# A change to a kernel

A Trainium2 kernel in raw Bass. Each change is traced through the code before it is run; then its result is given, and at the end why.

## The inputs

From the reference program:

~~~python
kernel_name = 'mk_flamingo_gated_d1_seqx_r8_a2ba96'
~~~

The reference program's inputs, by name, type and shape:

~~~text
x: float32 [4, 256, 256]
ctx_1024: float32 [4, 256, 128]
fside_BxSx2_0: float32 [4, 256, 2]
g_xattn: float32 [1]
g_ffn: float32 [1]
L0_xattn_Wq: float32 [256, 256]
L0_xattn_Wkv: float32 [128, 512]
L0_xattn_Wout: float32 [256, 256]
L0_xattn_bout: float32 [256]
L0_ffn_sw1: float32 [2, 256, 176]
L0_ffn_sb1: float32 [2, 176]
L0_ffn_sw2: float32 [2, 176, 256]
L0_ffn_sb2: float32 [2, 256]
L0_ffn_rw1: float32 [32, 256, 176]
L0_ffn_rb1: float32 [32, 176]
L0_ffn_rw2: float32 [32, 176, 256]
L0_ffn_rb2: float32 [32, 256]
L0_ffn_router_w: float32 [256, 32]
L0_ffn_router_b: float32 [32]
~~~

## The kernel

This version passes the check below. Parts that the changes do not touch are left out, as marked.

~~~python
from contextlib import ExitStack
import numpy as np
import concourse.bass as bass
from concourse import mybir
ALU = mybir.AluOpType
ACT = mybir.ActivationFunctionType
AX = mybir.AxisListType
F32 = mybir.dt.float32
F32R = mybir.dt.float32r
BF16 = mybir.dt.bfloat16
P = 128
WARM_UP, WARM_GAP = 14, 16
BANK = 512
def gated_cross_attention_moe(
    nc, x, ctx, pos, g_xattn, g_ffn, wq, wkv, wout, bout,
    sw1, sb1, sw2, sb2, rw1, rb1, rw2, rb2, router_w, router_b, out,
):
    B, N, D = x.shape
    C = ctx.shape[2]
    HD = 8
    H = D // HD
    NT = B * N // P
    TB = N // P
    KD = D // P
    GH = 4
    HR = P // GH
    NG = H // GH
    GROUPS = B * NG
    TOK = B * N
    HALF = TOK // 2
    SCALE = float(1.0 / np.sqrt(np.float32(HD)))
    EPS = 1e-5
    NS, _, HID = sw1.shape
    NE = rw1.shape[0]
    TOPK = 6
    RT = NE * HID // P
    assert RT * P == NE * HID and HALF == BANK and C == P
    SFULL, SREST = divmod(NS * HID, P)
    SHT = SFULL + 1
    TILES = SHT + RT
    SB_ROW = RT
    R_MAX = 3 * HD
    with ExitStack() as keep:
        def sb(name, shape, dt=F32, where=keep):
            return where.enter_context(nc.sbuf_tensor(name, shape, dt))
        def sem(name):
            return keep.enter_context(nc.semaphore(name))
# ... lines 48 to 50 left out
        ident = sb("ident", [P, P])
# ... lines 52 to 60 left out
        rtw_sb = sb("rtw_sb", [P, KD, NE])
        rtb_sb = sb("rtb_sb", [P, NE])
# ... lines 63 to 69 left out
        early = ExitStack()
        def sa(name, shape, dt=F32):
            return sb(name, shape, dt, early)
        wq_sb = sa("wq_sb", [P, KD, D])
# ... lines 74 to 78 left out
        trig = sa("trig", [P, 2, NT, 4])
        cos8 = sa("cos8", [P, NT, 4, 2])
        sin8 = sa("sin8", [P, NT, 4, 2])
        xn = sa("xn", [P, B, TB, D])
        xnT = sa("xnT", [P, B, TB, KD, P])
        ctxT = sa("ctxT", [P, NT, P])
        rot1 = sa("rot1", [P, TB, D])
        rot2 = sa("rot2", [P, TB, D])
        qk32 = sa("qk32", [P, 2, TB, D])
        Qx = sa("Qx", [P, NT, H, HR], F32R)
        Kx = sa("Kx", [P, NT, H, HR], F32R)
        Vx = sa("Vx", [P, NT, H, HR])
        QK = [sa(f"QK{i}", [P, 2, N], F32R) for i in range(4)]
        Kd = [sa(f"Kd{i}", [P, GH, N], F32R) for i in range(4)]
        QT = [sa(f"QT{i}", [P, N], F32R) for i in range(2)]
        nmax = [sa(f"nmax{i}", [P, TB, GH]) for i in range(2)]
        probs = [sa(f"probs{i}", [P, TB, GH, N]) for i in range(2)]
        oT = [sa(f"oT{i}", [P, N]) for i in range(2)]
        rden = [sa(f"rden{i}", [P, TB, GH]) for i in range(2)]
        early.close()
        w1h = [sb(f"w1h{i}", [P, KD, P], F32R) for i in range(3)]
        w1l = [sb(f"w1l{i}", [P, KD, P], F32R) for i in range(3)]
        w2h = [sb(f"w2h{i}", [P, D], F32R) for i in range(3)]
        w2l = [sb(f"w2l{i}", [P, D], F32R) for i in range(3)]
        hot = sb("hot", [3 * NE, NE], BF16)
        owner = sb("owner", [3 * NE, RT * P], BF16)
# ... lines 105 to 113 left out
        hl = [sb(f"hl{i}", [P, TOK], F32R) for i in range(2)]
        xT32 = sb("xT32", [P, KD, TOK])
        xTh = sb("xTh", [P, KD, TOK], F32R)
        xTl = sb("xTl", [P, KD, TOK], F32R)
        late_names = dict(lg=[P, NT, NE], pr=[P, NT, NE], gt=[P, NT, NE], eq=[P, NT, NE], sel=[P, NT, NE])
        lg, pr, gt, eq, sel = (sb(n, s) for n, s in late_names.items())
        PAD = NE // 2
        cum = [sb(f"cum{i}", [P, NT, PAD + NE]) for i in range(2)]
        top8 = sb("top8", [P, NT, 8])
        red = sb("red", [P, 4, NT])
        gates = sb("gates", [P, NT, NE + NS])
        gparts = sb("gparts", [P, NT, 3, NE], BF16)
        gTf = sb("gTf", [NE + NS, TOK])
# ... lines 127 to 129 left out
        psum = keep.enter_context(nc.psum_tensor("psum", [P, 8, BANK], F32))
        banks = [psum[:, i, :] for i in range(8)]
        x_ld = [sem(f"x_ld{b}") for b in range(B)]
        w_ld = [sem(f"w_ld{c}") for c in range(2)]
        pos_ld, ctx_ld, wq_ld, wkv_ld, gate_ld, out_w_ld, bias_ld, b2_ld = (
            sem(n) for n in ("pos_ld", "ctx_ld", "wq_ld", "wkv_ld", "gate_ld", "out_w_ld", "bias_ld", "b2_ld"))
        ws_ld = sem("ws_ld")
        warm = sem("warm")
        b1_clear, ident_ok, pads_ok, pool_step = sem("b1_clear"), sem("ident_ok"), sem("pads_ok"), sem("pool_step")
        kd_clear, v_pads_ok = sem("kd_clear"), sem("v_pads_ok")
        dve_step, act_step = sem("dve_step"), sem("act_step")
        veps_ok, root_ok = sem("veps_ok"), sem("root_ok")
        ang_ok, trig_ok, xn_ok, xT_mm, xT_ok, cT_mm, cT_ok = (
            sem(n) for n in ("ang_ok", "trig_ok", "xn_ok", "xT_mm", "xT_ok", "cT_mm", "cT_ok"))
        q_mm, kv_mm, rot_ok, qkv_read, hi_ok, lo_ok, v_ok = (
            sem(n) for n in ("q_mm", "kv_mm", "rot_ok", "qkv_read", "hi_ok", "lo_ok", "v_ok"))
        t_mm, t_ok, s_mm, s_max, mhi_ok, m_ok, t2_mm, q2_ok, st_mm, exp_ok, pv_mm, o_ok, ot_mm, rd_ok, norm_ok = (
            sem(n) for n in ("t_mm", "t_ok", "s_mm", "s_max", "mhi_ok", "m_ok", "t2_mm", "q2_ok",
                             "st_mm", "exp_ok", "pv_mm", "o_ok", "ot_mm", "rd_ok", "norm_ok"))
        kd_ld = [sem(f"kd_ld{i}") for i in range(4)]
        aT_mm, aT_ok, pj_mm, xn2_ok, x2T_mm, x2T_ok, rt_mm, lg_ok, xh_ok, xl_ok, pj_ok, xb_ok = (
            sem(n) for n in ("aT_mm", "aT_ok", "pj_mm", "xn2_ok", "x2T_mm", "x2T_ok", "rt_mm", "lg_ok", "xh_ok", "xl_ok", "pj_ok", "xb_ok"))
        b1_mm, b1_ok, sub_ok, pexp_ok, gates_ok, gparts_ok, gT_mm, gTf_ok, gT3_ok, owner_ok = (
            sem(n) for n in ("b1_mm", "b1_ok", "sub_ok", "pexp_ok", "gates_ok", "gparts_ok", "gT_mm", "gTf_ok", "gT3_ok", "owner_ok"))
        half_ok, ws_hi, ws_ok, h_mm, g_mm, relu_ok, hg_ok, hh_ok, hl_ok, y_mm, act_sync, pool_sync = (
            sem(n) for n in ("half_ok", "ws_hi", "ws_ok", "h_mm", "g_mm", "relu_ok", "hg_ok", "hh_ok", "hl_ok", "y_mm", "act_sync", "pool_sync"))
        y_done, yb_mm, res_ok, stored = (sem(n) for n in ("y_done", "yb_mm", "res_ok", "stored"))
        yT_ok = [sem(f"yT_ok{half}") for half in range(2)]
        A_CT, A_XT, A_Q, A_B1 = banks[0:2], banks[6:8], banks[0:2], banks[7]
        A_KV = [psum[:, 2:4, :], psum[:, 4:6, :]]
        S_BANK, ST_BANK, O_BANK, T_BANK, T2_BANK = banks[0:2], banks[2:5], banks[5], banks[6], banks[7]
        C_AT, C_PJ, C_XT, C_RT = banks[0:2], banks[2:6], banks[6:8] + banks[0:2], banks[2]
        Y_BANK = banks[0:4]
        H_BANK, G_BANK = banks[4:6], banks[6:8]
        E_BANK = banks[4:8]
        xf = x.rearrange("b (t p) d -> p (b t) d", p=P)
        of = out.rearrange("b (t p) d -> p (b t) d", p=P)
        def rows_to_partitions(v, n):
            return v.partition_broadcast(n)
        block = keep.enter_context(nc.Block())
        @block.sync
        def _(sp):
# ... lines 172 to 175 left out
            sp.dma_start(wout_sb[:, :, :], wout.rearrange("(k p) n -> p k n", p=P)).then_inc(out_w_ld, 16)
            sp.dma_start(rtw_sb[:, :, :], router_w.rearrange("(k p) n -> p k n", p=P)).then_inc(out_w_ld, 16)
            sp.dma_start(bout_sb[:, :], rows_to_partitions(bout, P)).then_inc(out_w_ld, 16)
            sp.dma_start(rtb_sb[:, :], rows_to_partitions(router_b, P)).then_inc(out_w_ld, 16)
            sp.dma_start(b2_sb[0:NE, :], rb2).then_inc(b2_ld, 16)
            sp.dma_start(b2_sb[NE:NE + NS, :], sb2).then_inc(b2_ld, 16)
# ... lines 182 to 200 left out
            for c in range(2):
# ... lines 202 to 204 left out
                t0, t1 = c * RT // 2, (c + 1) * RT // 2
                sp.dma_start(w2[:, t0:t1, :], w2v[:, t0:t1, :]).then_inc(w_ld[c], 16)
            for b in range(B):
                sp.wait_ge(res_ok, b + 1)
# ... lines 209 to 211 left out
        def _(pool):
            steps = [0]
            def then(ins):
                steps[0] += 1
                ins.then_inc(pool_step, 1)
                pool.wait_ge(pool_step, steps[0])
            pool.memset(b1rows[:, :], 0.0).then_inc(b1_clear, 1)
            then(pool.memset(ident[:, :], 0.0))
            then(pool.affine_select(out=ident[:, :], in_=ident[:, :], compare_op=ALU.not_equal, fill=1.0,
                                    base=0, pattern=[[-1, P]], channel_multiplier=1))
            pool.tensor_copy(ident_b[:, :], ident[:, :]).then_inc(ident_ok, 1)
            pool.memset(Qx[:, :, :, R_MAX:HR].bitcast(F32), 0.0).then_inc(pads_ok, 1)
            for i in range(4):
                last = pool.memset(Kd[i][:, :, :].bitcast(F32), 0.0)
            last.then_inc(kd_clear, 1)
            pool.memset(Vx[:, :, :, HD + 1:HR], 0.0).then_inc(v_pads_ok, 1)
            pool.memset(Vx[:, :, :, HD:HD + 1], 1.0).then_inc(v_pads_ok, 1)
            for b in range(B):
                pool.wait_ge(hi_ok, 2 * b + 1)
                rows = slice(TB * b, TB * b + TB)
                q32, k32 = (qk32[:, n].rearrange("p t (h d) -> p t h d", d=HD) for n in range(2))
                pool.tensor_tensor(Kx[:, rows, :, 2 * HD:3 * HD], k32, Kx[:, rows, :, 0:HD], ALU.subtract).then_inc(lo_ok, 1)
                pool.wait_ge(hi_ok, 2 * b + 2)
                pool.tensor_tensor(Qx[:, rows, :, HD:2 * HD], q32, Qx[:, rows, :, 0:HD], ALU.subtract).then_inc(lo_ok, 1)
            pool.wait_ge(act_step, 2)
            pool.wait_ge(out_w_ld, 64)
            then(pool.tensor_scalar(bout_sb[:, :], bout_sb[:, :], gx[:, 0:1], None, ALU.mult))
            pool.wait_ge(xn_ok, NT)
            pool.tensor_tensor(x_sb[:, :, :], x_sb[:, :, :], bout_sb[:, :].unsqueeze(1).to_broadcast([P, NT, D]),
                               ALU.add).then_inc(xb_ok, 1)
            pool.wait_ge(q_mm, B)
            pool.wait_ge(kv_mm, NT)
            pool.wait_ge(rot_ok, 2 * B)
            then(pool.memset(hot[:, :], 0.0))
            for part in range(3):
                then(pool.affine_select(out=hot[:, :], in_=hot[:, :], compare_op=ALU.not_equal, fill=1.0,
                                        base=-NE * part, pattern=[[-1, NE]], channel_multiplier=1))
            pool.tensor_copy(owner[:, :].rearrange("p (e h) -> p e h", h=HID),
                             hot[:, :].unsqueeze(2).to_broadcast([3 * NE, NE, HID])).then_inc(owner_ok, 1)
            pool.wait_ge(ws_ld, 16 * (KD + 2))
            for t in range(SHT):
# ... lines 253 to 261 left out
            def shared_low_part(u):
                t, half = u // 2, u % 2
                rows = P if t < SFULL else SREST
                cols = slice(half * HALF, (half + 1) * HALF)
                pool.wait_ge(hh_ok, u + 1)
                pool.tensor_tensor(hl[t % 2][0:rows, cols], hr[half][0:rows, :], hh[t % 2][0:rows, cols],
                                   ALU.subtract).then_inc(hl_ok, 1)
            pool.wait_ge(norm_ok, GROUPS)
            pool.memset(gates[:, :, NE:NE + NS], 1.0 / NS).then_inc(half_ok, 1)
            for b in range(B):
                cols = slice(TB * b * P, TB * (b + 1) * P)
                pool.wait_ge(xh_ok, b + 1)
                pool.tensor_tensor(xTl[:, :, cols], xT32[:, :, cols], xTh[:, :, cols], ALU.subtract).then_inc(xl_ok, 1)
            for u in range(2 * SHT):
                shared_low_part(u)
            for c in range(2):
                pool.wait_ge(w_ld[c], 16 * (KD + 1))
                with pool.Fori(c * RT // 4, (c + 1) * RT // 4) as it:
# ... lines 280 to 298 left out
        def _(act):
# ... lines 300 to 305 left out
            def square_root(n, tiles):
                act.wait_ge(veps_ok, n)
                act.activation(root[:, tiles], veps[:, tiles], ACT.Sqrt).then_inc(root_ok, 1)
            def evacuate(b):
                act.wait_ge(xT_mm, b + 1)
                act.activation(xnT[:, b], A_XT[b % 2].rearrange("p (t k q) -> p t k q", t=TB, k=KD), ACT.Copy).then_inc(xT_ok, 1)
            for c in range(2):
                act.wait_ge(cT_mm, c + 1)
                act.activation(ctxT[:, c * NT // 2:(c + 1) * NT // 2, :], A_CT[c].rearrange("p (t q) -> p t q", q=P),
                               ACT.Copy).then_inc(cT_ok, 1)
            square_root(1, slice(0, NT))
            def read_values(b):
                act.wait_ge(kv_mm, TB * (b + 1))
                for t in range(TB):
                    act.activation(Vx[:, TB * b + t, :, 0:HD], A_KV[b % 2][:, t, D:2 * D].rearrange("p (h d) -> p h d", d=HD),
                                   ACT.Copy).then_inc(v_ok, 1)
            def evacuate_t(i):
                act.wait_ge(t_mm, i + 1)
                if i >= 4:
                    act.wait_ge(s_mm, 4 * (i - 3))
                    act.wait_ge(kd_ld[i % 4], 64 * (i // 4))
                act.activation(QK[i % 4][:, :, :], T_BANK[:, :].rearrange("p (a n) -> p a n", a=2), ACT.Copy).then_inc(t_ok, 1)
            def high_parts(b):
                rows = slice(TB * b, TB * b + TB)
                q32, k32 = (qk32[:, n].rearrange("p t (h d) -> p t h d", d=HD) for n in range(2))
                act.wait_ge(rot_ok, 2 * b + 1)
                act.activation(Kx[:, rows, :, 0:HD], k32, ACT.Copy).then_inc(hi_ok, 1)
                act.activation(Kx[:, rows, :, HD:2 * HD], k32, ACT.Copy)
                act.wait_ge(rot_ok, 2 * b + 2)
                act.activation(Qx[:, rows, :, 0:HD], q32, ACT.Copy).then_inc(hi_ok, 1)
                act.activation(Qx[:, rows, :, 2 * HD:3 * HD], q32, ACT.Copy).then_inc(qkv_read, 1)
            read_values(0)
            read_values(1)
# ... lines 339 to 345 left out
            act.dma_start(w2s[0:SREST, SFULL, :], sflat2[SFULL * P:NS * HID, :]).then_inc(ws_ld, 16)
            for b in range(B):
                high_parts(b)
                if b + 2 < B:
                    read_values(b + 2)
                    evacuate(b + 2)
                if b == B - 2:
                    evacuate_t(0)
                    evacuate_t(1)
            act.wait_ge(gate_ld, 32)
            act.activation(gx[:, :], gx[:, :], ACT.Tanh).then_inc(act_step, 1)
            act.activation(gf[:, :], gf[:, :], ACT.Tanh).then_inc(act_step, 1)
            def exponentials(g, n):
                kt, hp = n // 2, n % 2
                if n == 0 and g >= 2:
                    act.wait_ge(pv_mm, 2 * (g - 1))
                act.wait_ge(st_mm, 4 * g + n + 1)
                act.activation(probs[g % 2][:, kt, 2 * hp:2 * hp + 2, :],
                               ST_BANK[(4 * g + n) % 3][:, :].rearrange("p (h q) -> p h q", h=2),
                               ACT.Exp, scale=SCALE).then_inc(exp_ok, 1)
            def step(i):
                g = i - 1
                if 0 <= g < GROUPS:
                    act.wait_ge(t2_mm, g + 1)
                    if g >= 2:
                        act.wait_ge(st_mm, 4 * (g - 1))
                    act.activation(QT[g % 2][:, :], T2_BANK[:, 0:N], ACT.Copy).then_inc(q2_ok, 1)
                if i + 2 < GROUPS:
                    evacuate_t(i + 2)
# ... lines 375 to 377 left out
                if 0 <= i - 2 < GROUPS:
                    act.wait_ge(pv_mm, 2 * (i - 1))
                    if i - 2 >= 2:
                        act.wait_ge(ot_mm, i - 3)
                    act.activation(oT[i % 2][:, :], O_BANK[:, 0:N], ACT.Copy).then_inc(o_ok, 1)
                if 0 <= g < GROUPS:
                    exponentials(g, 2)
# ... lines 385 to 388 left out
            for b in range(B):
                act.wait_ge(aT_mm, b + 1)
                act.activation(attnT[:, b], C_AT[b % 2].rearrange("p (t k q) -> p t k q", t=TB, k=KD),
                               ACT.Copy).then_inc(aT_ok, 1)
            square_root(2, slice(0, NT))
            def second_rows(b):
                act.wait_ge(x2T_mm, b + 1)
                cols = slice(TB * b * P, TB * (b + 1) * P)
                act.activation(xT32[:, :, cols].rearrange("p k (t q) -> p k t q", t=TB),
                               C_XT[b].rearrange("p (t k q) -> p k t q", t=TB, k=KD), ACT.Copy).then_inc(x2T_ok, 1)
            def second_rows_high(b):
                cols = slice(TB * b * P, TB * (b + 1) * P)
                act.wait_ge(x2T_ok, b + 1)
                act.activation(xTh[:, :, cols], xT32[:, :, cols], ACT.Copy).then_inc(xh_ok, 1)
            for b in range(B):
                second_rows(b)
            for b in range(B):
                second_rows_high(b)
            act.wait_ge(sub_ok, 1)
            act.activation(pr[:, :, :], lg[:, :, :], ACT.Exp).then_inc(pexp_ok, 1)
            act.wait_ge(b1_ok, 2)
            def relu_static(u):
                t, half = u // 2, u % 2
# ... lines 412 to 420 left out
                act.activation(hh[t % 2][0:rows, half * HALF:(half + 1) * HALF], hr[half][0:rows, :],
                               ACT.Copy).then_inc(hh_ok, 1)
            for u in range(2 * SHT):
                relu_static(u)
            for n, half in enumerate((1, 0)):
                act.wait_ge(gT_mm, n + 2)
                act.activation(gTf[:, half * HALF:(half + 1) * HALF], G_BANK[half][0:NE + NS, :],
                               ACT.Copy).then_inc(gTf_ok, 1)
            with act.Fori(0, RT // 2) as it:
                for j in range(2):
# ... lines 431 to 437 left out
            for half in range(2):
                act.wait_ge(y_done, half + 1)
                act.activation(yT[:, 0, half * HALF:(half + 1) * HALF], Y_BANK[half][:, :], ACT.Copy).then_inc(yT_ok[half], 1)
        @block.vector
        def _(dve):
            steps = [0]
            def then(ins):
                steps[0] += 1
                ins.then_inc(dve_step, 1)
                dve.wait_ge(dve_step, steps[0])
            TWO_PI = 2 * np.pi
            C1 = float(np.float32(6.28125))
            C2 = float(np.float32(TWO_PI - 6.28125))
            ROUND = float(1.5 * 2 ** 23)
            PI_BELOW = float(np.nextafter(np.float32(np.pi), np.float32(0)))
# ... lines 453 to 467 left out
            def statistics(first, n):
                for t in range(first, first + n):
                    ins = dve.bn_stats(stats[:, t, :], x_sb[:, t, :])
                return ins
            roots = [0]
            def inverse_deviation(first, n):
                rows = slice(first, first + n)
                for t in range(first, first + n):
                    ins = dve.bn_aggr(mv[:, t, :], stats[:, t, :])
                then(ins)
                dve.tensor_scalar(veps[:, rows], mv[:, rows, 1], EPS, None, ALU.add).then_inc(veps_ok, 1)
                roots[0] += 1
                dve.wait_ge(root_ok, roots[0])
                then(dve.reciprocal(rstd[:, rows], root[:, rows]))
                then(dve.tensor_tensor(newton[:, rows], rstd[:, rows], rstd[:, rows], ALU.mult))
                then(dve.tensor_tensor(newton[:, rows], newton[:, rows], veps[:, rows], ALU.mult))
                then(dve.tensor_scalar(newton[:, rows], newton[:, rows], -0.5, 1.5, ALU.mult, ALU.add))
                then(dve.tensor_tensor(rstd[:, rows], rstd[:, rows], newton[:, rows], ALU.mult))
            def normalise_rows(b, dst, done):
                for t in range(TB):
                    n = TB * b + t
                    dve.tensor_scalar(dst[:, t, :], x_sb[:, n, :], mv[:, n, 0:1], rstd[:, n:n + 1],
                                      ALU.subtract, ALU.mult).then_inc(done, 1)
            def rotate(b, n, psum):
                rows = slice(TB * b, TB * b + TB)
                c8, s8 = (v[:, rows].rearrange("p t f c -> p t (f c)").unsqueeze(2).to_broadcast([P, TB, H, 8])
                          for v in (cos8, sin8))
                src = psum.rearrange("p t (h d) -> p t h d", d=HD)
                t1, t2 = (v[:, :, :].rearrange("p t (h d) -> p t h d", d=HD) for v in (rot1, rot2))
                before = 2 * b + (1 - n)
                if before:
                    dve.wait_ge(rot_ok, before)
                dve.tensor_tensor(t1, src, c8, ALU.mult)
                then(dve.tensor_tensor(t2, src, s8, ALU.mult))
                pairs = [v.rearrange("p t (m c) -> p (t m) c", c=2) for v in (rot1[:, :, :], rot2[:, :, :], qk32[:, n])]
                if b:
                    dve.wait_ge(qkv_read, b)
                    dve.wait_ge(lo_ok, 2 * b)
                dve.tensor_tensor(pairs[2][:, :, 0], pairs[0][:, :, 0], pairs[1][:, :, 1], ALU.add)
                dve.tensor_tensor(pairs[2][:, :, 1], pairs[0][:, :, 1], pairs[1][:, :, 0], ALU.add).then_inc(rot_ok, 1)
            for b in range(B):
                dve.wait_ge(x_ld[b], 16)
# ... lines 510 to 514 left out
            dve.wait_ge(trig_ok, 1)
            dve.tensor_copy(cos8[:, :, :, :], trig[:, 1].unsqueeze(3).to_broadcast([P, NT, 4, 2]))
            dve.tensor_copy(sin8[:, :, :, 0], trig[:, 0])
            then(dve.tensor_scalar(sin8[:, :, :, 1], trig[:, 0], -1.0, None, ALU.mult))
            for b in range(B):
                dve.wait_ge(v_ok, TB * (b + 1))
                rotate(b, 1, A_KV[b % 2][:, :, 0:D])
                dve.wait_ge(q_mm, b + 1)
                rotate(b, 0, A_Q[b % 2].rearrange("p (t n) -> p t n", t=TB))
            dve.wait_ge(b1_mm, 1)
            dve.tensor_copy(b1cols[:, :], A_B1[:, 0:TILES]).then_inc(b1_ok, 1)
            dve.tensor_scalar(b1half[:, :], A_B1[:, SB_ROW:TILES], 1.0 / NS, None, ALU.mult).then_inc(b1_ok, 1)
            def row_max(i, n):
                qt, hp = n // 2, n % 2
                if n == 0 and i >= 2:
                    dve.wait_ge(m_ok, i - 1)
                dve.wait_ge(s_mm, 4 * i + n + 1)
                dve.tensor_reduce(nmax[i % 2][:, qt, 2 * hp:2 * hp + 2],
                                  S_BANK[n % 2][:, :].rearrange("p (h k) -> p h k", h=2),
                                  AX.X, ALU.max, negate=True).then_inc(s_max, 1)
            def normalise(i):
                b, g = i // NG, i % NG
                o = T2_BANK[:, 0:TB * P].rearrange("p (t h c) -> p t h c", t=TB, h=GH)
                if i >= 2:
                    dve.wait_ge(norm_ok, i - 1)
                dve.wait_ge(ot_mm, i + 1)
                dve.reciprocal(rden[i % 2][:, :, :], o[:, :, :, HD]).then_inc(rd_ok, 1)
                dve.wait_ge(rd_ok, i + 1)
                dst = attn[:, TB * b:TB * b + TB, GH * HD * g:GH * HD * (g + 1)].rearrange("p t (h d) -> p t h d", d=HD)
                dve.tensor_tensor(dst, o[:, :, :, 0:HD],
                                  rden[i % 2][:, :, :].unsqueeze(3).to_broadcast([P, TB, GH, HD]),
                                  ALU.mult).then_inc(norm_ok, 1)
            for i in range(GROUPS + 3):
                if i < GROUPS:
# ... lines 549 to 562 left out
            dve.wait_ge(act_step, 2)
            dve.wait_ge(xb_ok, 1)
            for s in range(B + 1):
                if s < B:
                    rows = slice(TB * s, TB * s + TB)
                    dve.wait_ge(pj_mm, s + 1)
                    dve.scalar_tensor_tensor(out=x_sb[:, rows, :], in0=C_PJ[s].rearrange("p (t n) -> p t n", t=TB),
                                             scalar=gx[:, 0:1], in1=x_sb[:, rows, :],
                                             op0=ALU.mult, op1=ALU.add).then_inc(pj_ok, 1)
                if s:
                    dve.wait_ge(pj_ok, s)
                    ins = statistics(TB * (s - 1), TB)
            then(ins)
            inverse_deviation(0, NT)
            for b in range(B):
                normalise_rows(b, xn2[:, b], xn2_ok)
            dve.wait_ge(rt_mm, 1)
            dve.tensor_tensor(lg[:, :, :], C_RT[:, 0:NT * NE].rearrange("p (t e) -> p t e", t=NT),
                              rtb_sb[:, :].unsqueeze(1).to_broadcast([P, NT, NE]), ALU.add).then_inc(lg_ok, 1)
            def per_expert(v):
                return v.unsqueeze(2).to_broadcast([P, NT, NE])
            dve.wait_ge(lg_ok, 1)
            then(dve.tensor_reduce(red[:, 0], lg[:, :, :], AX.X, ALU.max))
            dve.tensor_tensor(lg[:, :, :], lg[:, :, :], per_expert(red[:, 0]), ALU.subtract).then_inc(sub_ok, 1)
            for c in cum:
                dve.memset(c[:, :, 0:PAD], 0.0)
            dve.wait_ge(pexp_ok, 1)
            then(dve.tensor_reduce(red[:, 1], pr[:, :, :], AX.X, ALU.add))
# ... lines 591 to 621 left out
            with dve.Fori(0, RT // 2) as it:
                for j in range(2):
                    for half in range(2):
# ... lines 625 to 630 left out
                        dve.wait_ge(relu_ok, u + 1)
                        dve.tensor_tensor(hg[half][:, :], hr[half][:, :], G_BANK[half][:, :], ALU.mult).then_inc(hg_ok, 1)
                        dve.wait_ge(y_mm, it * 2 + (tt - 1))
                        dve.wait_ge(hg_ok, r + 1)
                        dve.tensor_copy(hh[tt % 2][:, cols], hg[half][:, :]).then_inc(hh_ok, 1)
                        dve.wait_ge(hh_ok, u + 1)
                        dve.tensor_tensor(hl[tt % 2][:, cols], hg[half][:, :], hh[tt % 2][:, cols],
                                          ALU.subtract).then_inc(hl_ok, 1)
            def second_half_rows(half):
                dve.wait_ge(y_done, half + 1)
                dve.tensor_copy(yT[:, 1, half * HALF:(half + 1) * HALF], Y_BANK[2 + half][:, :]).then_inc(yT_ok[half], 1)
            second_half_rows(0)
            second_half_rows(1)
            for b in range(B):
                rows = slice(TB * b, TB * b + TB)
                dve.wait_ge(yb_mm, b + 1)
                dve.scalar_tensor_tensor(out=res[:, rows, :], in0=E_BANK[b].rearrange("p (t n) -> p t n", t=TB),
                                         scalar=gf[:, 0:1], in1=x_sb[:, rows, :],
                                         op0=ALU.mult, op1=ALU.add).then_inc(res_ok, 1)
        @block.tensor
        def _(pe):
            pe.wait_ge(ident_ok, 1)
            def keep_warm(n, bank, count):
                for _ in range(n):
                    ins = pe.matmul(bank[:, 0:P], ident[:, :], ident[:, :], start=True, stop=True)
                ins.then_inc(warm, 1)
                pe.wait_ge(warm, count)
            keep_warm(WARM_UP, A_B1, 1)
            pe.wait_ge(ctx_ld, 16)
# ... lines 660 to 663 left out
            def transposed_rows(b):
                pe.wait_ge(xn_ok, TB * (b + 1))
                if b >= 2:
                    pe.wait_ge(xT_ok, b - 1)
                for t in range(TB):
                    for k in range(KD):
                        n = (t * KD + k) * P
                        ins = pe.transpose(A_XT[b % 2][:, n:n + P], xn[:, b, t, k * P:(k + 1) * P], ident[:, :])
                ins.then_inc(xT_mm, 1)
            def keys_values(b):
                pe.wait_ge(wkv_ld, 16)
                if b >= 2:
                    pe.wait_ge(rot_ok, 2 * (b - 2) + 1)
                    pe.wait_ge(v_ok, TB * (b - 1))
                for t in range(TB):
                    pe.matmul(A_KV[b % 2][:, t, :], ctxT[:, TB * b + t, :], wkv_sb[:, :], start=True, stop=True).then_inc(kv_mm, 1)
            def queries(b):
                pe.wait_ge(xT_ok, b + 1)
                pe.wait_ge(wq_ld, 16)
                if b >= 2:
                    pe.wait_ge(rot_ok, 2 * (b - 1))
                for t in range(TB):
                    for k in range(KD):
                        ins = pe.matmul(A_Q[b % 2][:, t * D:(t + 1) * D], xnT[:, b, t, k, :], wq_sb[:, k, :],
                                        start=(k == 0), stop=(k == KD - 1))
                ins.then_inc(q_mm, 1)
            pe.wait_ge(cT_ok, 2)
# ... lines 691 to 701 left out
            def transposes(i):
                b, g = i // NG, i % NG
                if g == 0:
                    pe.wait_ge(qkv_read, b + 1)
                    pe.wait_ge(lo_ok, 2 * (b + 1))
                if i:
                    pe.wait_ge(t_ok, i)
                for a, src in enumerate((Qx, Kx)):
                    for t in range(TB):
                        n = (a * TB + t) * P
                        ins = pe.transpose(T_BANK[:, n:n + P],
                                           src[:, TB * b + t, GH * g:GH * g + GH, :].rearrange("p h r -> p (h r)").bitcast(F32),
                                           ident[:, :])
                ins.then_inc(t_mm, 1)
            def scores(i, n):
                qt, hp = n // 2, n % 2
                if n == 0:
                    pe.wait_ge(kd_ld[i % 4], 64 * (i // 4 + 1))
                    pe.wait_ge(t_ok, i + 1)
                if 4 * i + n >= 2:
                    pe.wait_ge(s_max, 4 * i + n - 1)
                pe.matmul(S_BANK[n % 2], QK[i % 4][:, 0, qt * P:(qt + 1) * P], Kd[i % 4][:, 2 * hp:2 * hp + 2, :],
                          start=True, stop=True).then_inc(s_mm, 1)
            def transposes_with_max(i):
                b, g = i // NG, i % NG
                pe.wait_ge(m_ok, i + 1)
                if i >= 3:
                    pe.wait_ge(norm_ok, i - 2)
                for t in range(TB):
                    ins = pe.transpose(T2_BANK[:, t * P:(t + 1) * P],
                                       Qx[:, TB * b + t, GH * g:GH * g + GH, :].rearrange("p h r -> p (h r)").bitcast(F32),
                                       ident[:, :])
                ins.then_inc(t2_mm, 1)
            def shifted_scores(i, n):
                kt, hp = n // 2, n % 2
                if n == 0:
                    pe.wait_ge(q2_ok, i + 1)
                if 4 * i + n >= 3:
                    pe.wait_ge(exp_ok, 4 * i + n - 2)
                for h in range(2):
                    ins = pe.matmul(ST_BANK[(4 * i + n) % 3][:, h * N:(h + 1) * N],
                                    Kd[i % 4][:, 2 * hp + h, kt * P:(kt + 1) * P], QT[i % 2][:, :], start=True, stop=True)
                ins.then_inc(st_mm, 1)
            def values(i, kt):
                b, g = i // NG, i % NG
                pe.wait_ge(exp_ok, 4 * i + 2 * (kt + 1))
                if kt == 0 and i:
                    pe.wait_ge(o_ok, i)
                for h in range(GH):
                    ins = pe.matmul(O_BANK[HR * h:HR * h + HR, 0:N], Vx[:, TB * b + kt, GH * g + h, :],
                                    probs[i % 2][:, kt, h, :], start=(kt == 0), stop=(kt == TB - 1))
                ins.then_inc(pv_mm, 1)
            def outputs(i):
                pe.wait_ge(o_ok, i + 1)
                pe.wait_ge(q2_ok, min(i + 3, GROUPS))
                if i:
                    pe.wait_ge(norm_ok, i)
                for t in range(TB):
                    ins = pe.transpose(T2_BANK[:, t * P:(t + 1) * P], oT[i % 2][:, t * P:(t + 1) * P], ident[:, :])
                ins.then_inc(ot_mm, 1)
            pe.wait_ge(pads_ok, 2)
            pe.wait_ge(xT_ok, 3)
            transposes(0)
            queries(3)
            pe.wait_ge(bias_ld, 48)
            pe.wait_ge(xT_ok, 4)
            pe.transpose(A_B1[:, 0:TILES], b1rows[:, :], ident[0:TILES, 0:TILES]).then_inc(b1_mm, 1)
            transposes(1)
            pe.wait_ge(v_pads_ok, 2)
            pe.wait_ge(rot_ok, 2 * B)
            pe.wait_ge(v_ok, NT)
            pe.wait_ge(b1_ok, 2)
            for i in range(GROUPS + 3):
                new, shifted, weighted = i < GROUPS, 0 <= i - 1 < GROUPS, 0 <= i - 2 < GROUPS
                if new:
                    scores(i, 0)
# ... lines 778 to 800 left out
            def attention_transposed(b):
                if b >= 2:
                    pe.wait_ge(aT_ok, b - 1)
                for t in range(TB):
                    for k in range(KD):
                        n = (t * KD + k) * P
                        ins = pe.transpose(C_AT[b % 2][:, n:n + P], attn[:, TB * b + t, k * P:(k + 1) * P], ident[:, :])
                ins.then_inc(aT_mm, 1)
            def output_projection(b):
                pe.wait_ge(aT_ok, b + 1)
                for t in range(TB):
                    for k in range(KD):
                        ins = pe.matmul(C_PJ[b][:, t * D:(t + 1) * D], attnT[:, b, t, k, :], wout_sb[:, k, :],
                                        start=(k == 0), stop=(k == KD - 1))
                ins.then_inc(pj_mm, 1)
            def second_rows_transposed(b):
                pe.wait_ge(xn2_ok, TB * (b + 1))
                for t in range(TB):
                    for k in range(KD):
                        n = (t * KD + k) * P
                        ins = pe.transpose(C_XT[b][:, n:n + P], xn2[:, b, t, k * P:(k + 1) * P], ident[:, :])
                ins.then_inc(x2T_mm, 1)
            def router_scores(b):
                pe.wait_ge(x2T_ok, b + 1)
                for t in range(TB * b, TB * b + TB):
                    for k in range(KD):
                        ins = pe.matmul(C_RT[:, t * NE:(t + 1) * NE], xT32[:, k, t * P:(t + 1) * P], rtw_sb[:, k, :],
                                        start=(k == 0), stop=(k == KD - 1))
                return ins
            attention_transposed(0)
            attention_transposed(1)
            for b in range(B):
                output_projection(b)
                if b + 2 < B:
                    attention_transposed(b + 2)
            keep_warm(WARM_GAP, C_XT[0], 2)
            pe.wait_ge(pj_ok, B)
            for b in range(B):
                second_rows_transposed(b)
            for b in range(B):
                ins = router_scores(b)
            ins.then_inc(rt_mm, 1)
            def hidden(t, k2, rows, r=None):
                for half in range(2):
                    u = t * 2 + half
                    if not isinstance(t, int) or t:
                        pe.wait_ge(relu_ok, u - 1)
                        pe.wait_ge(hl_ok, u - 1)
                    pe.wait_ge(ws_ok, t * 2 + 1)
                    cols = slice(half * HALF, (half + 1) * HALF)
                    parts = [(w, v, k) for w, v in ((w1h, xTh), (w1l, xTh), (w1h, xTl)) for k in range(KD)]
                    for n, (w, v, k) in enumerate(parts):
                        if isinstance(t, int) and t == 0 and n in (0, 2 * KD):
                            pe.wait_ge(xl_ok if n else xh_ok, B // 2 * (half + 1))
                        ins = pe.matmul(H_BANK[half][0:rows, :], w[k2][:, k, 0:rows], v[:, k, cols],
                                        start=(n == 0), stop=(n == len(parts) - 1))
                    ins.then_inc(h_mm, 1)
                    if r is not None:
                        if isinstance(r, int) and r == 0 and half == 0:
                            pe.wait_ge(gTf_ok, 2)
                        pe.matmul(G_BANK[half], owner[:, bass.ds(r * P, P)], gT3[:, cols],
                                  start=True, stop=True).then_inc(g_mm, 1)
            def result(t, k2, rows, halves=(0, 1), first=False, last=False):
                pe.wait_ge(ws_ok, t * 2 + 2)
                for half in halves:
                    pe.wait_ge(hl_ok, t * 2 + half + 1)
                    cols = slice(half * HALF, (half + 1) * HALF)
                    for k in range(KD):
                        wc = slice(k * P, (k + 1) * P)
                        for n, (w, v) in enumerate(((w2h, hh), (w2l, hh), (w2h, hl))):
                            ins = pe.matmul(Y_BANK[2 * k + half], w[k2][0:rows, wc], v[t % 2 if isinstance(t, int) else k2][0:rows, cols],
                                            start=(first and n == 0), stop=(last and n == 2), skip_group_check=True)
                return ins
            hidden(0, 0, P)
            pe.wait_ge(lg_ok, 1)
            for t in range(SHT - 1):
                hidden(t + 1, t + 1, P if t + 1 < SFULL else SREST)
                result(t, t, P, first=(t == 0)).then_inc(y_mm, 1)
            def gates_transposed(half):
                for c in range(NT // 2):
                    ins = pe.transpose(G_BANK[half][0:NE + NS, c * P:(c + 1) * P], gates[:, half * (NT // 2) + c, :], ident[:, :])
                ins.then_inc(gT_mm, 1)
# ... lines 883 to 915 left out
_INS = ['x', 'ctx_1024', 'fside_BxSx2_0', 'g_xattn', 'g_ffn', 'L0_xattn_Wq', 'L0_xattn_Wkv', 'L0_xattn_Wout',
        'L0_xattn_bout', 'L0_ffn_sw1', 'L0_ffn_sb1', 'L0_ffn_sw2', 'L0_ffn_sb2', 'L0_ffn_rw1', 'L0_ffn_rb1',
        'L0_ffn_rw2', 'L0_ffn_rb2', 'L0_ffn_router_w', 'L0_ffn_router_b']
_OUTS = [((4, 256, 256), 'float32')]
def kernel(**inputs):
# ... lines 921 to 926 left out
    for name in _INS:
        a = _np.ascontiguousarray(inputs[name])
        arrays[f"in_{name}_dram"] = a
        args.append(nc.dram_tensor(f"in_{name}_dram", a.shape, _mybir.dt.from_np(a.dtype), kind="ExternalInput").ap())
    for i, (shape, dtype) in enumerate(_OUTS):
        dt = _mybir.dt.from_np(_np.dtype(dtype))
        args.append(nc.dram_tensor(f"out_{i}_dram", shape, dt, kind="ExternalOutput").ap())
# ... lines 934 to 938 left out
~~~

## The check

Each version is built for the chip and then run in the instruction-level simulator with its race detector on. The run must end, and the outputs must be finite and agree with the reference within bounds. A version can fail by a data race, a semaphore race, a deadlock, NaN or inf, wrong values, a read of memory that it has not written, or a refusal by the build. The simulator fills memory that was never written with NaN and refuses most reads of bytes that still belong to an earlier tile.

## Change 1, to the kernel above

~~~diff
--- before.py
+++ after.py
@@ -9,7 +9,7 @@
 F32R = mybir.dt.float32r
 BF16 = mybir.dt.bfloat16
 P = 128
-WARM_UP, WARM_GAP = 14, 16
+WARM_UP, WARM_START, WARM_GAP = 14, 16, 23
 BANK = 512
 def gated_cross_attention_moe(
     nc, x, ctx, pos, g_xattn, g_ffn, wq, wkv, wout, bout,
@@ -82,8 +82,6 @@
         xn = sa("xn", [P, B, TB, D])
         xnT = sa("xnT", [P, B, TB, KD, P])
         ctxT = sa("ctxT", [P, NT, P])
-        rot1 = sa("rot1", [P, TB, D])
-        rot2 = sa("rot2", [P, TB, D])
         qk32 = sa("qk32", [P, 2, TB, D])
         Qx = sa("Qx", [P, NT, H, HR], F32R)
         Kx = sa("Kx", [P, NT, H, HR], F32R)
@@ -95,6 +93,9 @@
         probs = [sa(f"probs{i}", [P, TB, GH, N]) for i in range(2)]
         oT = [sa(f"oT{i}", [P, N]) for i in range(2)]
         rden = [sa(f"rden{i}", [P, TB, GH]) for i in range(2)]
+        turned = [v[:, :, :, :].rearrange("p t h n -> p (t h n)").rearrange("p (n s t c) -> p n s t c", n=2, s=2, t=TB)
+                  for v in probs]
+        lgT = sa("lgT", [P, N])
         early.close()
         w1h = [sb(f"w1h{i}", [P, KD, P], F32R) for i in range(3)]
         w1l = [sb(f"w1l{i}", [P, KD, P], F32R) for i in range(3)]
@@ -134,7 +135,8 @@
         pos_ld, ctx_ld, wq_ld, wkv_ld, gate_ld, out_w_ld, bias_ld, b2_ld = (
             sem(n) for n in ("pos_ld", "ctx_ld", "wq_ld", "wkv_ld", "gate_ld", "out_w_ld", "bias_ld", "b2_ld"))
         ws_ld = sem("ws_ld")
-        warm = sem("warm")
+        warm, turn_mul = sem("warm"), sem("turn_mul")
+        lgT_mm, lgT_ok = sem("lgT_mm"), sem("lgT_ok")
         b1_clear, ident_ok, pads_ok, pool_step = sem("b1_clear"), sem("ident_ok"), sem("pads_ok"), sem("pool_step")
         kd_clear, v_pads_ok = sem("kd_clear"), sem("v_pads_ok")
         dve_step, act_step = sem("dve_step"), sem("act_step")
@@ -147,18 +149,19 @@
             sem(n) for n in ("t_mm", "t_ok", "s_mm", "s_max", "mhi_ok", "m_ok", "t2_mm", "q2_ok",
                              "st_mm", "exp_ok", "pv_mm", "o_ok", "ot_mm", "rd_ok", "norm_ok"))
         kd_ld = [sem(f"kd_ld{i}") for i in range(4)]
-        aT_mm, aT_ok, pj_mm, xn2_ok, x2T_mm, x2T_ok, rt_mm, lg_ok, xh_ok, xl_ok, pj_ok, xb_ok = (
-            sem(n) for n in ("aT_mm", "aT_ok", "pj_mm", "xn2_ok", "x2T_mm", "x2T_ok", "rt_mm", "lg_ok", "xh_ok", "xl_ok", "pj_ok", "xb_ok"))
+        aT_mm, aT_ok, pj_mm, xn2_ok, x2T_mm, x2T_ok, rt_mm, lg_ok, xl_ok, pj_ok, xb_ok = (
+            sem(n) for n in ("aT_mm", "aT_ok", "pj_mm", "xn2_ok", "x2T_mm", "x2T_ok", "rt_mm", "lg_ok", "xl_ok", "pj_ok", "xb_ok"))
         b1_mm, b1_ok, sub_ok, pexp_ok, gates_ok, gparts_ok, gT_mm, gTf_ok, gT3_ok, owner_ok = (
             sem(n) for n in ("b1_mm", "b1_ok", "sub_ok", "pexp_ok", "gates_ok", "gparts_ok", "gT_mm", "gTf_ok", "gT3_ok", "owner_ok"))
         half_ok, ws_hi, ws_ok, h_mm, g_mm, relu_ok, hg_ok, hh_ok, hl_ok, y_mm, act_sync, pool_sync = (
             sem(n) for n in ("half_ok", "ws_hi", "ws_ok", "h_mm", "g_mm", "relu_ok", "hg_ok", "hh_ok", "hl_ok", "y_mm", "act_sync", "pool_sync"))
         y_done, yb_mm, res_ok, stored = (sem(n) for n in ("y_done", "yb_mm", "res_ok", "stored"))
+        xh_ok = [sem(f"xh_ok{half}") for half in range(2)]
         yT_ok = [sem(f"yT_ok{half}") for half in range(2)]
         A_CT, A_XT, A_Q, A_B1 = banks[0:2], banks[6:8], banks[0:2], banks[7]
         A_KV = [psum[:, 2:4, :], psum[:, 4:6, :]]
         S_BANK, ST_BANK, O_BANK, T_BANK, T2_BANK = banks[0:2], banks[2:5], banks[5], banks[6], banks[7]
-        C_AT, C_PJ, C_XT, C_RT = banks[0:2], banks[2:6], banks[6:8] + banks[0:2], banks[2]
+        C_AT, C_PJ, C_XT, C_RTT, C_RT = banks[0:2], banks[2:6], banks[6:8] + banks[0:2], banks[2], banks[3]
         Y_BANK = banks[0:4]
         H_BANK, G_BANK = banks[4:6], banks[6:8]
         E_BANK = banks[4:8]
@@ -270,7 +273,7 @@
             pool.memset(gates[:, :, NE:NE + NS], 1.0 / NS).then_inc(half_ok, 1)
             for b in range(B):
                 cols = slice(TB * b * P, TB * (b + 1) * P)
-                pool.wait_ge(xh_ok, b + 1)
+                pool.wait_ge(xh_ok[b // (B // 2)], b % (B // 2) + 1)
                 pool.tensor_tensor(xTl[:, :, cols], xT32[:, :, cols], xTh[:, :, cols], ALU.subtract).then_inc(xl_ok, 1)
             for u in range(2 * SHT):
                 shared_low_part(u)
@@ -349,8 +352,9 @@
                 if b + 2 < B:
                     read_values(b + 2)
                     evacuate(b + 2)
+                if b == B - 3:
+                    evacuate_t(0)
                 if b == B - 2:
-                    evacuate_t(0)
                     evacuate_t(1)
             act.wait_ge(gate_ld, 32)
             act.activation(gx[:, :], gx[:, :], ACT.Tanh).then_inc(act_step, 1)
@@ -399,10 +403,12 @@
             def second_rows_high(b):
                 cols = slice(TB * b * P, TB * (b + 1) * P)
                 act.wait_ge(x2T_ok, b + 1)
-                act.activation(xTh[:, :, cols], xT32[:, :, cols], ACT.Copy).then_inc(xh_ok, 1)
+                act.activation(xTh[:, :, cols], xT32[:, :, cols], ACT.Copy).then_inc(xh_ok[1], 1)
             for b in range(B):
                 second_rows(b)
-            for b in range(B):
+            act.wait_ge(lgT_mm, B)
+            act.activation(lgT[:, :], C_RTT[:, 0:N], ACT.Copy).then_inc(lgT_ok, 1)
+            for b in range(B // 2, B):
                 second_rows_high(b)
             act.wait_ge(sub_ok, 1)
             act.activation(pr[:, :, :], lg[:, :, :], ACT.Exp).then_inc(pexp_ok, 1)
@@ -488,18 +494,21 @@
                     n = TB * b + t
                     dve.tensor_scalar(dst[:, t, :], x_sb[:, n, :], mv[:, n, 0:1], rstd[:, n:n + 1],
                                       ALU.subtract, ALU.mult).then_inc(done, 1)
-            def rotate(b, n, psum):
+            def multiply_turns(b, n, psum):
                 rows = slice(TB * b, TB * b + TB)
                 c8, s8 = (v[:, rows].rearrange("p t f c -> p t (f c)").unsqueeze(2).to_broadcast([P, TB, H, 8])
                           for v in (cos8, sin8))
                 src = psum.rearrange("p t (h d) -> p t h d", d=HD)
-                t1, t2 = (v[:, :, :].rearrange("p t (h d) -> p t h d", d=HD) for v in (rot1, rot2))
-                before = 2 * b + (1 - n)
-                if before:
-                    dve.wait_ge(rot_ok, before)
-                dve.tensor_tensor(t1, src, c8, ALU.mult)
-                then(dve.tensor_tensor(t2, src, s8, ALU.mult))
-                pairs = [v.rearrange("p t (m c) -> p (t m) c", c=2) for v in (rot1[:, :, :], rot2[:, :, :], qk32[:, n])]
+                if b >= 2:
+                    dve.wait_ge(rot_ok, 2 * (b - 1))
+                for part, factor in enumerate((c8, s8)):
+                    ins = dve.tensor_tensor(turned[b % 2][:, n, part].rearrange("p t (h d) -> p t h d", d=HD),
+                                            src, factor, ALU.mult)
+                ins.then_inc(turn_mul, 1)
+            def add_turns(b, n):
+                pairs = [v.rearrange("p t (m c) -> p (t m) c", c=2)
+                         for v in (turned[b % 2][:, n, 0], turned[b % 2][:, n, 1], qk32[:, n])]
+                dve.wait_ge(turn_mul, 2 * b + 2 - n)
                 if b:
                     dve.wait_ge(qkv_read, b)
                     dve.wait_ge(lo_ok, 2 * b)
@@ -518,9 +527,11 @@
             then(dve.tensor_scalar(sin8[:, :, :, 1], trig[:, 0], -1.0, None, ALU.mult))
             for b in range(B):
                 dve.wait_ge(v_ok, TB * (b + 1))
-                rotate(b, 1, A_KV[b % 2][:, :, 0:D])
+                multiply_turns(b, 1, A_KV[b % 2][:, :, 0:D])
                 dve.wait_ge(q_mm, b + 1)
-                rotate(b, 0, A_Q[b % 2].rearrange("p (t n) -> p t n", t=TB))
+                multiply_turns(b, 0, A_Q[b % 2].rearrange("p (t n) -> p t n", t=TB))
+                add_turns(b, 1)
+                add_turns(b, 0)
             dve.wait_ge(b1_mm, 1)
             dve.tensor_copy(b1cols[:, :], A_B1[:, 0:TILES]).then_inc(b1_ok, 1)
             dve.tensor_scalar(b1half[:, :], A_B1[:, SB_ROW:TILES], 1.0 / NS, None, ALU.mult).then_inc(b1_ok, 1)
@@ -576,12 +587,18 @@
             inverse_deviation(0, NT)
             for b in range(B):
                 normalise_rows(b, xn2[:, b], xn2_ok)
+            for b in range(B // 2):
+                dve.wait_ge(x2T_ok, b + 1)
+                cols = slice(TB * b * P, TB * (b + 1) * P)
+                dve.tensor_copy(xTh[:, :, cols], xT32[:, :, cols]).then_inc(xh_ok[0], 1)
             dve.wait_ge(rt_mm, 1)
-            dve.tensor_tensor(lg[:, :, :], C_RT[:, 0:NT * NE].rearrange("p (t e) -> p t e", t=NT),
-                              rtb_sb[:, :].unsqueeze(1).to_broadcast([P, NT, NE]), ALU.add).then_inc(lg_ok, 1)
+            for t in range(TB):
+                dve.tensor_tensor(lg[:, :, :].rearrange("p (b t) e -> p b t e", t=TB)[:, :, t],
+                                  C_RT[:, t * P:(t + 1) * P].rearrange("p (b e) -> p b e", b=B),
+                                  rtb_sb[:, :].unsqueeze(1).to_broadcast([P, B, NE]), ALU.add).then_inc(lg_ok, 1)
             def per_expert(v):
                 return v.unsqueeze(2).to_broadcast([P, NT, NE])
-            dve.wait_ge(lg_ok, 1)
+            dve.wait_ge(lg_ok, TB)
             then(dve.tensor_reduce(red[:, 0], lg[:, :, :], AX.X, ALU.max))
             dve.tensor_tensor(lg[:, :, :], lg[:, :, :], per_expert(red[:, 0]), ALU.subtract).then_inc(sub_ok, 1)
             for c in cum:
@@ -767,6 +784,7 @@
             pe.wait_ge(xT_ok, 4)
             pe.transpose(A_B1[:, 0:TILES], b1rows[:, :], ident[0:TILES, 0:TILES]).then_inc(b1_mm, 1)
             transposes(1)
+            keep_warm(WARM_START, T2_BANK, 2)
             pe.wait_ge(v_pads_ok, 2)
             pe.wait_ge(rot_ok, 2 * B)
             pe.wait_ge(v_ok, NT)
@@ -822,23 +840,25 @@
                 ins.then_inc(x2T_mm, 1)
             def router_scores(b):
                 pe.wait_ge(x2T_ok, b + 1)
-                for t in range(TB * b, TB * b + TB):
-                    for k in range(KD):
-                        ins = pe.matmul(C_RT[:, t * NE:(t + 1) * NE], xT32[:, k, t * P:(t + 1) * P], rtw_sb[:, k, :],
-                                        start=(k == 0), stop=(k == KD - 1))
-                return ins
+                for k in range(KD):
+                    ins = pe.matmul(C_RTT[NE * b:NE * b + NE, 0:N], rtw_sb[:, k, :],
+                                    xT32[:, k, N * b:N * b + N], start=(k == 0), stop=(k == KD - 1))
+                ins.then_inc(lgT_mm, 1)
             attention_transposed(0)
             attention_transposed(1)
             for b in range(B):
                 output_projection(b)
                 if b + 2 < B:
                     attention_transposed(b + 2)
-            keep_warm(WARM_GAP, C_XT[0], 2)
+            keep_warm(WARM_GAP, C_XT[0], 3)
             pe.wait_ge(pj_ok, B)
             for b in range(B):
                 second_rows_transposed(b)
             for b in range(B):
-                ins = router_scores(b)
+                router_scores(b)
+            pe.wait_ge(lgT_ok, 1)
+            for t in range(TB):
+                ins = pe.transpose(C_RT[:, t * P:(t + 1) * P], lgT[:, t * P:(t + 1) * P], ident[:, :])
             ins.then_inc(rt_mm, 1)
             def hidden(t, k2, rows, r=None):
                 for half in range(2):
@@ -851,7 +871,10 @@
                     parts = [(w, v, k) for w, v in ((w1h, xTh), (w1l, xTh), (w1h, xTl)) for k in range(KD)]
                     for n, (w, v, k) in enumerate(parts):
                         if isinstance(t, int) and t == 0 and n in (0, 2 * KD):
-                            pe.wait_ge(xl_ok if n else xh_ok, B // 2 * (half + 1))
+                            if n:
+                                pe.wait_ge(xl_ok, B // 2 * (half + 1))
+                            else:
+                                pe.wait_ge(xh_ok[half], B // 2)
                         ins = pe.matmul(H_BANK[half][0:rows, :], w[k2][:, k, 0:rows], v[:, k, cols],
                                         start=(n == 0), stop=(n == len(parts) - 1))
                     ins.then_inc(h_mm, 1)
@@ -872,7 +895,7 @@
                                             start=(first and n == 0), stop=(last and n == 2), skip_group_check=True)
                 return ins
             hidden(0, 0, P)
-            pe.wait_ge(lg_ok, 1)
+            pe.wait_ge(lg_ok, TB)
             for t in range(SHT - 1):
                 hidden(t + 1, t + 1, P if t + 1 < SFULL else SREST)
                 result(t, t, P, first=(t == 0)).then_inc(y_mm, 1)
~~~

### Trace

1. Hunks in order.
 - `WARM_START` = 23 matmuls is the middle name, since the tuple is `14, 16, 23`: `WARM_UP` 14, `WARM_START` 16, `WARM_GAP` 23.
 - `rot1`, `rot2` go (4096 bytes per partition); `turned` views `probs`; `lgT` [P, N] (1024 bytes) ends the early region.
 - New semaphores `turn_mul`, `lgT_mm`, `lgT_ok`; `xh_ok` becomes a pair.
 - `C_RTT` = bank 2, `C_RT` moves to bank 3.
 - Pool's `xTl` wait is re-indexed.
 - ACT: `evacuate_t(0)` moves to b == 1; `xTh` keeps b = 2, 3 only; `lgT` is copied.
 - DVE: `rotate` splits into `multiply_turns` and `add_turns`; DVE copies `xTh` for b = 0, 1; the `lg` add becomes TB instructions.
 - PE: `keep_warm(WARM_START, T2_BANK, 2)` after `transposes(1)`; router transposed; the gap `keep_warm` now counts 3; waits on `xh_ok[half]` and `lg_ok` TB.

2. Sizes. `_OUTS` gives B = 4, N = 256, D = 256, so TB = 2, NT = 8, KD = 2, H = 32, NG = 8, GROUPS = 32. The view `"p (b e)"` over 128 columns with b = 4 has e = 32, which must equal NE. NE's source is not printed; PAD, `hot` with 3*NE = 96 rows and the new partition bases 0, 32, 64, 96 all fit 32.

3. `turned`. `probs` holds 2*4*256 = 2048 elements; n, s, t = 2, 2, 2 leaves c = 256 = D. `turned[b % 2][:, n, part]` is [P, 2, 256], and each (n, part) is its own block. Are the adds' reads ordered after the multiplies? `turn_mul` reaches 2b+1 after n = 1 and 2b+2 after n = 0; the wait is `2 * b + 2 - n`, giving 1 and 2 for b = 0, 5 and 6 for b = 2, 7 and 8 for b = 3. Both multiplies sit on a strict FIFO, the second carrying the increment.
 Reuse at b = 2 waits `rot_ok` 2, the total after both adds of b = 0; b = 3 waits 4. These match.
 The first true `probs` write waits `st_mm`, and PE reaches shifted scores only after `pe.wait_ge(rot_ok, 2 * B)`. That is ordered.

4. Changed meaning of `rot_ok`. The odd value 2b+1 now arrives only after `q_mm` b+1. `keys_values(2)` waits `rot_ok` 1, so it needs `queries(0)` earlier on PE; `keys_values(3)` needs `queries(1)`. PE's order there falls in lines 691 to 701, left out, so this possible cycle is neither closed nor shown. The bank reads themselves are covered: an add of b follows both multiplies of b, so the old wait values are at least as strong.

5. `evacuate_t(0)` at b = 1. It follows `evacuate(3)` and waits `t_mm` 1. `transposes(0)` waits `xT_ok` 3 (from `evacuate(2)`, at b = 0), `qkv_read` 1 and `lo_ok` 2, all from b = 0. Nothing printed there needs ACT's later work, so no cycle shows. `transposes(0)` writes bank 6 = `A_XT[0]`, whose last read was `evacuate(2)`, covered by `xT_ok` 3.

6. `keep_warm(WARM_START, T2_BANK, 2)`. The body writes `bank[:, 0:P]`, so bank 7, columns 0 to 127, all 128 partitions, 16 times. `A_B1` is `banks[7]` as well. Who still reads it? PE's order is:
 `pe.transpose(A_B1[:, 0:TILES], ...).then_inc(b1_mm, 1)`
 `transposes(1)`
 `keep_warm(WARM_START, T2_BANK, 2)`
 then `pe.wait_ge(v_pads_ok, 2)`, `rot_ok`, `v_ok`, and finally `pe.wait_ge(b1_ok, 2)`.
 DVE waits `b1_mm` 1, then reads `A_B1[:, 0:TILES]` into `b1cols`, and `A_B1[:, SB_ROW:TILES]` into `b1half`. The two ranges overlap from column 0.

7. Could another wait order those DVE reads before the matmuls? `transposes(1)` has g = 1, so it skips the `qkv_read` and `lo_ok` waits and waits only `t_ok` 1, which ACT raises after `evacuate_t(0)`. The PE waits just ahead of the bias transpose are `bias_ld` 48 and `xT_ok` 4. None descends from `b1_ok`. The wait inside `keep_warm` comes after its matmuls and is on its own increment.
 DVE's side: the `b1cols` copy follows the whole b loop, whose b = 3 trip waits `q_mm` 4, raised by `queries(3)`, just ahead on PE, then `qkv_read` 3 and `lo_ok` 6, which need ACT's `high_parts(2)`. ACT reaches that only after `evacuate_t(0)`, whose `t_ok` also releases `transposes(1)`. So DVE still has its last rotations ahead while PE is free to run the matmuls.
 Neither side orders the write against the read: `b1_mm` orders only the transpose before the reads. If PE wins, `b1cols` takes columns of the identity instead of the biases, finite but wrong. If they meet in time, the Trainium skill's PSUM page says that two engines on one bank and quadrant collide without arbitration. This is an unordered pair on every schedule.

8. Router, briefly. `C_RTT[NE * b:NE * b + NE, 0:N]` writes quadrant b of bank 2; stationary [128, 32], moving 256 columns, output 1 KiB, within a bank. One group per quadrant, so the `start` of one b does not clear another's bits, as the PSUM page states per quadrant. ACT waits `lgT_mm` 4, copies, and PE transposes after `lgT_ok` 1 into bank 3, free since `pj_ok` B. The `lg` view [p, b, e] at fixed t matches column t*128 + b*32 + e, as lgT row 32b+e holds batch b. `lg_ok` rises by 2 and both waits say TB; PE's later Y writes follow it.

9. `xh_ok`. DVE raises `xh_ok[0]` twice, ACT `xh_ok[1]` twice; Pool waits 1, 2 on each, PE 2 on each. One engine feeds each semaphore. ACT's `x2T_ok` wait for b = 2, 3 stands. `xTh` is rounded by a DVE copy to F32R, a plain dtype-converting copy, legal in SBUF.

10. Space and overlap. The early region shrinks by 3072 bytes net. Tensors from `qk32` on move down 4096, so late tensors written while early ones live could meet them. `w1h` to `w2l` take 12288, `hot` 64, `owner` RT*256; `qk32` starts at 23296 or more (2048 + 768 + 8192 + 8192 + 4096, plus the left-out tensors such as `wkv_sb`). Lines 105 to 113 are not printed, so this stays open. `lgT` lies last in that region; which late tensor shares its bytes cannot be formed either.

11. Weighing: steps 4 and 10 leave unseen lines. Step 7 rests wholly on printed lines and holds on every schedule: bank 7 is rewritten by warm-up matmuls while DVE's `b1cols` and `b1half` reads are still due, since `pe.wait_ge(b1_ok, 2)` stands below the new call. With the race detector on, that is expected to be reported before any value comparison.

Verdict before the run: it fails with a data race (chance of passing: 4 in 100).

### Result

The version failed with a data race.

~~~text
PsumBankConflict: PSUM bank conflict (core 0): DVE READ(psum) and the earlier PE WRITE(psum) both use PSUM bank 7, partitions 0-31, and nothing orders them: the earlier instruction is PE instruction #85 and engine DVE is only synchronized with PE instructions through #67.
Prior Instruction I-2343 :  PE Matmult out=[dt.float32@psum_set+3584:[[4096, 128], [1, 128]]] in=[dt.float32@ident_set:[[128, 128], [1, 128]], dt.float32@ident_set:[[128, 128], [1, 128]]] start_tensor_calc=True stop_tensor_calc=True tile_size=(128, 128) tile_position=(0, 0) 
Current Instruction I-1440 : DVE TensorCopy wait:S[b1_mm]>=1 out=[dt.float32@b1cols_set:[[47, 128], [1, 47]]] in=[dt.float32@psum_set+3584:[[4096, 128], [1, 47]]]  update:S[b1_ok]++1
~~~

## Trying a fix

Steps 6 and 7 found it: PE instruction #85 is a `WARM_START` matmul into bank 7; the unordered reader is DVE's 47-column `b1cols` copy, synchronized only through #67. Bank 0 after `rot_ok` 6 supplies order without moving the warm-up behind `b1_ok`.

~~~diff
--- before.py
+++ after.py
@@ -785,5 +785,6 @@
             pe.transpose(A_B1[:, 0:TILES], b1rows[:, :], ident[0:TILES, 0:TILES]).then_inc(b1_mm, 1)
             transposes(1)
-            keep_warm(WARM_START, T2_BANK, 2)
+            pe.wait_ge(rot_ok, 2 * (B - 1))
+            keep_warm(WARM_START, S_BANK[0], 2)
             pe.wait_ge(v_pads_ok, 2)
             pe.wait_ge(rot_ok, 2 * B)
~~~

Bank 0's last query reader is `multiply_turns(2, 0)`. `add_turns(2, 0)` waits for its `turn_mul` 6 and raises `rot_ok` 6, so the matmuls follow that read; the first scores follow them on PE. The new wait cannot add a cycle, since PE waits for `rot_ok` 8 directly afterwards. Bank 7 is left to the bias reads. The remaining risk is a later fault, chiefly `lgT` sharing bytes with late tensors whose places are not printed. Chance of passing: 83 in 100.

The patched version passed the check.

The run confirms that bank 0 after `rot_ok` 6 removes the conflict in the simulator; the patched version was not run on a chip. The patch cures the fault. It gives up starting the matmuls straight after `transposes(1)`, and its wait also takes in the adds of b = 2, where `turn_mul` 6 would cover the read. "directly afterwards" is false: `pe.wait_ge(v_pads_ok, 2)` comes before the `rot_ok` 8 wait. The new bank and the new wait were not tested apart.

## Why change 1 failed

Two engines' accesses to one PSUM bank and quadrant need a wait between them, here from the last reader back to PE; the message and the PSUM page give the rule. Before the change, no PE write to bank 7 stood between the bias transpose and `pe.wait_ge(b1_ok, 2)`. On a chip, the identity can replace the biases, and a collision raises an error and mostly gives readers wrong data.

The trace in hindsight. Steps 6 and 7 decided it, with the right pair and cause.

Step 1: "`WARM_START` = 23 matmuls" is false; it is 16, as the same line then says.
Step 6: "The two ranges overlap from column 0" is false of DVE's two reads: the second starts at `SB_ROW`, which is RT.
Step 2: "NE's source is not printed" is false of the line `NE = rw1.shape[0]`, which is printed.

Step 4's possible cycle, resting on left-out lines, is settled: DVE reached the bias copy, which follows every rotation. Step 10's doubt about early and late tensors sharing bytes is settled as far as the check goes: the patched version left `lgT` in the early region and passed.

To carry over. When filler matmuls are added to a PSUM bank, list every name that aliases the bank and check that a wait ordered after each other engine's accesses to the old data stands before the filler, not only after it.
